# A change to a kernel

A Trainium2 kernel in raw Bass. Each change is traced through the code before it is run; then its result is given, and at the end why.

## The inputs

From the reference program:

~~~python
kernel_name = 'mk_adj_ffn_d2_adj_r2_dc3b48'
~~~

The reference program's inputs, by name, type and shape:

~~~text
x: float32 [32, 256, 128]
adj: float32 [32, 256, 256]
L0_gnn_W_rel: float32 [128, 128]
L0_gnn_b_rel: float32 [128]
L0_gnn_W_root: float32 [128, 128]
L0_gnn_ln_gamma: float32 [128]
L0_gnn_ln_beta: float32 [128]
L0_ffn_Wr: float32 [128, 8]
L0_ffn_br: float32 [8]
L0_ffn_W1: float32 [8, 128, 256]
L0_ffn_b1: float32 [8, 256]
L0_ffn_W2: float32 [8, 256, 128]
L0_ffn_b2: float32 [8, 128]
L0_ffn_gamma: float32 [128]
L0_ffn_beta: float32 [128]
L1_gnn_W_t: float32 [128, 128]
L1_gnn_b_t: float32 [128]
L1_gnn_W_h: float32 [128, 128]
L1_gnn_theta: float32 [128, 128]
L1_ffn_router_w: float32 [8, 128]
L1_ffn_w1: float32 [8, 341, 128]
L1_ffn_w2: float32 [8, 128, 341]
L1_ffn_w3: float32 [8, 341, 128]
~~~

## The kernel

This version passes the check below. Parts that the changes do not touch are left out, as marked.

~~~python
import concourse.bass as bass
from concourse import mybir
from contextlib import ExitStack
P = 128
UNROLL = 4
PEEL = 12
LN_EPS = 1e-5
DEG_EPS = 1e-6
def pipeline(eng, count, lag, step, peel=PEEL, until=None, later=None, start=0):
    whole = count // UNROLL
    for n in range(start, peel):
        step(n, n % UNROLL)
    for first, end, do in ((peel, whole * UNROLL, step),) if until is None else ((peel, until, step), (until, whole * UNROLL, later)):
        with eng.Fori(first // UNROLL, end // UNROLL) as g:
            for u in range(UNROLL):
                do(g * UNROLL + u, u)
    for n in range(whole * UNROLL, count + lag):
        do(n, n % UNROLL)
# ... lines 19 to 22 left out
def live(n, lag, count):
    return not isinstance(n, int) or 0 <= n - lag < count
def reused(eng, done, m, depth, per=1):
    if not isinstance(m, int) or m >= depth:
        eng.wait_ge(done, (m - depth + 1) * per)
def build(nc, x, adj, W_rel, b_rel, W_root, g_gamma, g_beta, Wr, br, W1, b1, W2, b2, f_gamma, f_beta,
# ... lines 29 to 32 left out
    AX = mybir.AxisListType
    B, S, D = x.shape
    T = S // P
    NT = B * T
    E, _, F = W1.shape
    FC = F // P
    K = 2
    H = w1.shape[1]
# ... lines 41 to 48 left out
    CAPACITY = float(-(-B * S * 5 // (4 * E)))
    ctx = ExitStack()
    with ctx:
        def sb(name, shape, dt=F32):
            return ctx.enter_context(nc.sbuf_tensor(name, shape, dt))
        def pb(name, shape):
            return ctx.enter_context(nc.psum_tensor(name, shape, F32))
        def sem(name):
            return ctx.enter_context(nc.semaphore(name))
        def dram(name, shape, dt=F32):
            return nc.dram_tensor(name, shape, dt, kind="Internal").ap()
        adjT_dram = dram("adjT_dram", (B, P, T * S))
        X = sb("X", [P, NT, D])
        X0T = sb("X0T", [D, B * S])
        tok_sum = sb("tok_sum", [D, B])
        deg = sb("deg", [P, NT])
        bias1 = sb("bias1", [P, NT])
        rstd1 = sb("rstd1", [P, NT])
# ... lines 67 to 73 stand in the diff
        brel = sb("brel", [P, D])
        ones = sb("ones", [P, P])
        one_S = sb("one_S", [P, P])
        Wr_sb = sb("Wr_sb", [D, E])
        br_b = sb("br_b", [P, E])
        b2_sb = sb("b2_sb", [E, D])
        fgam = sb("fgam", [P, D])
        fbet = sb("fbet", [P, D])
        rank_e = sb("rank_e", [P, E])
        wk = sb("wk", [P, B, K])
# ... lines 84 to 92 stand in the diff
        Wc = sb("Wc", [D, 3, D])
        bt_row = sb("bt_row", [1, D])
        norm = sb("norm", [P, NT])
        w1T = sb("w1T", [D, E, H])
        w3T = sb("w3T", [D, E, H])
# ... lines 98 to 116 left out
        W2b = sb("W2b", [P, 4, K, FC, D])
# ... lines 118 to 121 left out
        AJ = sb("AJ", [P, 4, T, S])
# ... lines 123 to 138 left out
        hT = sb("hT", [D, 4, S])
# ... lines 140 to 142 left out
        st1 = sb("st1", [P, 2, T, 6])
        q1 = sb("q1", [P, 2, T])
        xp = sb("xp", [P, 2, T, D])
# ... lines 146 to 159 stand in the diff
        th = gflat[:, 1024:2048].rearrange("p (a t c) -> p a t c", a=4, t=T)
        dd = wflat[:, 0:512].rearrange("p (a t c) -> p a t c", a=2, t=T)
# ... lines 162 to 170 stand in the diff
        x0flat = X0T[:]
        at = [0]
        def carve(*shape):
# ... lines 174 to 202 left out
        s_id = sem("s_id"); s_ones = sem("s_ones"); s_row = sem("s_row"); s_wg = sem("s_wg"); s_colp = sem("s_colp"); s_col = sem("s_col")
        x_in = [sem(f"x_in{i}") for i in range(4)]
        adj_in = [sem(f"adj_in{i}") for i in range(4)]
        at_ps = sem("at_ps"); at_sb = sem("at_sb"); at_out = [sem(f"at_out{i}") for i in range(4)]
        stat = sem("stat"); pow0 = sem("pow0"); q_rdy = sem("q_rdy")
        ab_a = sem("ab_a"); nb1 = sem("nb1"); f_nb = sem("f_nb"); c_nb = sem("c_nb"); c_nb3 = sem("c_nb3"); z_rdy = sem("z_rdy"); xx_rdy = sem("xx_rdy")
# ... lines 209 to 216 stand in the diff
        s_wc = sem("s_wc"); c_deg = sem("c_deg"); c_norm = sem("c_norm")
        ws_in = sem("ws_in")
        wp_ps = sem("wp_ps"); wp_sb = sem("wp_sb")
        at_in = [sem(f"at_in{i}") for i in range(4)]
        c_st = sem("c_st"); c_q = sem("c_q"); c_pow = sem("c_pow"); c_z = sem("c_z"); c_zt = sem("c_zt"); c_xT = sem("c_xT"); c_p = sem("c_p")
        c_f1 = sem("c_f1"); c_pr = sem("c_pr"); c_hom = sem("c_hom"); c_o = sem("c_o"); c_mn = sem("c_mn"); c_exp = sem("c_exp")
        c_t2 = sem("c_t2"); x3_rdy = sem("x3_rdy"); c_st3 = sem("c_st3"); c_q3 = sem("c_q3"); c_pow3 = sem("c_pow3"); c_z3 = sem("c_z3");
        c_lgp = sem("c_lgp"); c_lg = sem("c_lg")
        qlink = sem("qlink"); q_sub = sem("q_sub"); q_exp = sem("q_exp"); q_M = sem("q_M"); q_rank = sem("q_rank"); q_read = sem("q_read"); q_done = sem("q_done"); q_etab = sem("q_etab")
        pad_out = sem("pad_out"); p_held = sem("p_held"); d_pad = sem("d_pad")
        d_row = sem("d_row"); d_sc = [sem(f"d_sc{i}") for i in range(4)]
        e_in = [sem(f"e_in{i}") for i in range(4)]
        e_xt = sem("e_xt"); e_xT = sem("e_xT"); e_is = sem("e_is"); e_gate = sem("e_gate"); e_dest = sem("e_dest"); e_h = sem("e_h"); e_silu = sem("e_silu"); e_hh = sem("e_hh")
        e_ht = sem("e_ht"); e_hT = sem("e_hT"); e_y = sem("e_y"); e_ys = sem("e_ys"); e_sc = [sem(f"e_sc{i}") for i in range(4)]
        o_in = [sem(f"o_in{i}") for i in range(4)]; o_b = sem("o_b"); o_out = [sem(f"o_out{i}") for i in range(4)]
        z_in = sem("z_in"); z_b = sem("z_b"); z_out = sem("z_out")
        block = ctx.enter_context(nc.Block())
        L_Z, L_ZT, L_HT, L_XX, L_AT, L_HREL, L_CONV, L_X1, L_XP, L_XPT = 1, 2, 3, 3, 4, 4, 5, 6, 7, 8
        LAG1 = L_XPT
# ... lines 236 to 241 stand in the diff
        ROUTE = B // BLOCKS + M_LGC
        GIVEN = NG - 2 * NTB
        N_XT, N_H, N_MUL, N_HT, N_Y, N_SC = 1, 2, 3, 4, 5, 6
        def tiles_beside(n):
            j = 2 * (n - ROUTE)
            return range(j, j + 2 if n < B + LAG4 - 1 else NTB)
        @block.sync
# ... lines 249 to 256 stand in the diff
                    sp.dma_start(raw[:, 0:HC - 1], w[e, 0:(HC - 1) * P].rearrange("(c p) d -> p c d", p=P)).then_inc(ws_in, 16)
                    sp.dma_start(raw[0:HL, HC - 1], w[e, (HC - 1) * P:H]).then_inc(ws_in, 16)
                sp.dma_start(w2_raw[e], w2[e]).then_inc(ws_in, 16)
            def load(n, u):
                if live(n, 0, B):
                    reused(sp, q_rdy, n, 4, per=3)
                    sp.dma_start(tokens(X, n), x[bass.ds(n, 1)].rearrange("o (t p) c -> p (o t) c", p=P)).then_inc(x_in[u], 16)
                m = n - L_ADJ
                if live(n, L_ADJ, B):
                    v = (u - L_ADJ) % 4
                    reused(sp, at_ps, m, 4)
                    sp.dma_start(AJ[:, v], adj[bass.ds(m, 1)].rearrange("o (t p) j -> p (o t) j", p=P)).then_inc(adj_in[v], 16)
                if isinstance(n, int) and n in range(4, 4 + 2 * E, 2):
                    load_raw(n // 2 - 2)
                m = n - L_STORE
                if live(n, L_STORE, B):
                    v = (u - L_STORE) % 4
                    sp.wait_ge(at_sb, m + 1)
                    sp.dma_start(adjT_dram[bass.ds(m, 1)].rearrange("o p f -> p (o f)"), AT[:, v].rearrange("p t i -> p (t i)")).then_inc(at_out[v], 16)
                if live(n, 0, B):
                    if isinstance(n, int) and n == 1:
                        sp.dma_start(Wr_sb[:], Wr).then_inc(s_cst, 16)
                        for i, w in enumerate((theta, W_h, W_t)):
                            sp.dma_start(Wc[:, i], w).then_inc(s_wc, 16)
# ... lines 281 to 286 stand in the diff
                        sp.dma_start(Wg[:, 0], W_rel).then_inc(s_wg, 16)
# ... lines 288 to 303 stand in the diff
                if isinstance(n, int) and n == 4:
                    sp.wait_ge(pad_out, 4)
                if isinstance(n, int) and n >= 4:
                    part = slots_dram[(n - 4) * (NG // 8) * P:(n - 3) * (NG // 8) * P]
                    sp.dma_start(part.rearrange("(g p) c -> p g c", p=P), pad_row[:].unsqueeze(1).to_broadcast([P, NG // 8, ROW])).then_inc(d_pad, 16)
                reused(sp, c_hom, n, 4)
                sp.dma_start(AT[:, u].rearrange("p t i -> p (t i)"), adjT_dram[bass.ds(n, 1)].rearrange("o p f -> p (o f)")).then_inc(at_in[u], 16)
            pipeline(sp, B, 0, load_adjT)
            for u in range(4):
                sp.wait_ge(d_sc[u], 16 * K * (NTB // 4))
# ... lines 314 to 318 left out
            for i in range(2):
                sp.wait_ge(d_sc[i], 16 * K * (NTB // 4 + NTB // 2))
# ... lines 321 to 349 left out
        def _(gp):
            gp.memset(ident[:], 0.0).then_inc(s_ones, 1)
            gp.memset(half[:], -0.5).then_inc(s_ones, 1)
            gp.memset(hrel[:, :, :, D:D + 1], 1.0).then_inc(s_ones, 1)
            gp.memset(ones[:], 1.0).then_inc(s_ones, 1)
            gp.memset(one_S[:], 1.0 / S).then_inc(s_ones, 1)
            gp.iota(rank_e[:], pattern=[[-1, E]], base=E, channel_multiplier=0, allow_small_or_imprecise_dtypes=True).then_inc(s_ones, 1)
# ... lines 357 to 368 left out
            def step(n, u):
                if live(n, 0, B):
                    gp.wait_ge(q_rdy, (n + 1) * 3)
                    gp.tensor_tensor(q[:, u], q[:, u], half[:, 0:4].rearrange("p (a t) -> p a t", a=2), ALU.pow).then_inc(pow0, 1)
                    reused(gp, xx_rdy, n, 4)
                    gp.wait_ge(pow0, n + 1)
                    gp.tensor_tensor(ab[:, u, 0], q[:, u, 0], ones[:, 0:T], ALU.add)
                    gp.tensor_tensor(ab[:, u, 1], q[:, u, 0], nm[:, u], ALU.mult).then_inc(ab_a, 1)
                m = n - L_X1
                if live(n, L_X1, B):
                    gp.wait_ge(q1_rdy, (m + 1) * 2)
                    gp.tensor_tensor(rstd1[:, bass.ds(m * T, T)], q1[:, (u - L_X1) % 2], half[:, 0:T], ALU.pow).then_inc(pow1, 1)
                    gp.wait_ge(pow1, m + 1)
                    gp.tensor_tensor(bias1[:, bass.ds(m * T, T)], rstd1[:, bass.ds(m * T, T)], nm1[:, (u - L_X1) % 2], ALU.mult).then_inc(nb1, 1)
            pipeline(gp, B, LAG1, step)
            gp.wait_ge(c_deg, 1)
# ... lines 385 to 400 stand in the diff
                if live(n, L_SUM, B):
                    reused(gp, x2_rdy, m, 4)
                    gp.tensor_tensor(xbeta[:, (u - L_SUM) % 4], tokens(X, m), fbet[:].unsqueeze(1).to_broadcast([P, T, D]), ALU.add).then_inc(f_xbeta, 1)
# ... lines 404 to 408 left out
            pipeline(gp, B, 0, ffn0)
            def held(done, value, before):
                if not isinstance(before, int) or before > 0:
# ... lines 412 to 444 left out
            def give(n, u, before):
                m = n - N_SC
                if live(n, N_SC, NG):
# ... lines 448 to 450 left out
                    gp.indirect_dma_start(y_dram, bass.IndirectOffsetOnAxis(ap=scatter_i[:, v:v + 1].bitcast(mybir.dt.uint32), axis=0),
                                          YS[:, v], None, bounds_check=K * NT * P - 1, oob_is_err=False).then_inc(e_sc[v], 16)
# ... lines 453 to 463 left out
        def _(act):
            act.wait_ge(s_colp, 1)
            act.activation(cols[:], ps_z[0][:, 0:NROW], ACT.Copy).then_inc(s_col, 1)
            act.wait_ge(s_col, 1)
            def step(n, u):
                m = n - L_XPT
                if live(n, L_XPT, B):
                    act.wait_ge(xp_ps, m + 1)
                    act.activation(X0T[:, bass.ds(m * S, S)], ps_xp[:, 0:S], ACT.Identity, accum_out=tok_sum[:, bass.ds(m, 1)]).then_inc(xp_sb, 1)
                m = n - L_XP
                if live(n, L_XP, B):
                    v = (u - L_XP) % 4
                    act.wait_ge(nb1, m + 1)
                    reused(act, xp_ps, m, 2)
                    for t in range(T):
                        last = act.activation(xp[:, v % 2, t], tile(X, m * T + t), ACT.Identity, scale=rstd1[:, bass.ds(m * T + t, 1)], bias=bias1[:, bass.ds(m * T + t, 1)])
                    last.then_inc(xp_rdy, 1)
                m = n - L_HT
                if live(n, L_HT, B):
                    v = (u - L_HT) % 4
                    act.wait_ge(z_ps, m + 1)
                    reused(act, cv_ps, m, 4)
                    act.activation(hT[:, v], ps_z[v % 2][:, 0:S], ACT.Identity, scale=cols[:, 0:1], bias=cols[:, 1:2]).then_inc(hT_rdy, 1)
                m = n - L_XX
                if live(n, L_XX, B):
                    v = (u - L_XX) % 4
                    act.wait_ge(ab_a, m + 1)
                    reused(act, x1_rdy, m, 4)
                    for t in range(T):
                        last = act.activation(xx[:, v, t], tile(X, m * T + t), ACT.Identity, scale=ab[:, v, 0, t:t + 1], bias=ab[:, v, 1, t:t + 1])
                    last.then_inc(xx_rdy, 1)
                m = n - L_AT
                if live(n, L_AT, B):
                    v = (u - L_AT) % 4
                    act.wait_ge(at_ps, m + 1)
                    reused(act, cv_ps, m, 4)
                    if not isinstance(m, int) or m >= 4:
                        act.wait_ge(at_out[v], (m - v) * 4)
                    act.activation(AT[:, v], ps_at[v % 2][:].rearrange("p (t i) -> p t i", t=T), ACT.Copy).then_inc(at_sb, 1)
                m = n - L_HREL
                if live(n, L_HREL, B):
                    v = (u - L_HREL) % 4
# ... lines 506 to 532 stand in the diff
                    v = (u - L_N) % 4
                    act.wait_ge(f_nb, m + 1)
                    for t in range(T):
                        last = act.activation(yb[:, v, t], yb[:, v, t], ACT.Identity, scale=q[:, v, 0, t:t + 1], bias=nb[:, v, t:t + 1])
                    last.then_inc(f_n, 1)
                if live(n, 0, B):
                    reused(act, f_sum, n, 4, per=2)
                    for t in range(T):
                        last = act.activation(xb[:, u, t], tile(X, n * T + t), ACT.Identity, scale=rstd1[:, bass.ds(n * T + t, 1)], bias=bias1[:, bass.ds(n * T + t, 1)])
                    last.then_inc(f_xn, 1)
                    reused(act, f_y, n, 2)
                    for k in range(K):
                        act.wait_ge(f_h, n * K + k + 1)
                        for c in range(FC):
                            act.activation(gT[:, u % 2, k, c], ps[(u % 2) * K + k][:, c * S:(c + 1) * S], ACT.Gelu,
                                           bias=b1s[:, bass.ds(n, 1), k, c:c + 1].rearrange("p b c -> p (b c)")).then_inc(f_g, 1)
            pipeline(act, B, 0, ffn0)
            def rows_out(j, v, turns):
                if not isinstance(turns, int) or turns > 0:
                    act.wait_ge(d_sc[v], turns * (16 * K))
# ... lines 553 to 555 left out
                act.activation(dispatch_i[:, v], slot[:, one].rearrange("p o k -> p (o k)"), ACT.Copy).then_inc(d_row, 1)
            def route_exp(b):
                of_block = slice(b * NTB, (b + 1) * NTB)
                act.wait_ge(q_sub, b + 1)
                act.activation(R_all[1][:, of_block], R_all[0][:, of_block], ACT.Exp).then_inc(q_exp, 1)
            def gnn1(n, u):
                m = n - M_X3
                if live(n, M_X3, B):
                    act.wait_ge(c_mn, m + 1)
                    reused(act, x3_rdy, m, 2)
                    act.activation(ee[:, (u - M_X3) % 2], mn[:, (u - M_X3) % 2], ACT.Exp).then_inc(c_exp, 1)
# ... lines 567 to 595 left out
                first, second = live(n, M_ZT, B), live(n, M_Z3T, B)
                if first or second:
# ... lines 598 to 603 left out
                    act.activation(turned[:, u % 2, part], ps[0][:, part], ACT.Copy).then_inc(c_xT, 1)
# ... lines 605 to 620 left out
            def ffn1(n, u):
# ... lines 622 to 636 left out
                if live(n, N_HT, NG):
# ... lines 638 to 640 left out
                    act.activation(hhT[:, v % 2].rearrange("p c s -> p (c s)"), ps[5][:, 0:HC * P], ACT.Copy).then_inc(e_hT, 1)
# ... lines 642 to 658 left out
        def _(dve):
# ... lines 660 to 668 left out
            def step(n, u):
# ... lines 670 to 673 left out
                if old:
                    dve.wait_ge(cv_ps, m + 1)
                    dve.tensor_tensor(cv[:, v % 2], pc[:, :, 0:D], brel[:].unsqueeze(1).to_broadcast([P, T, D]), ALU.add).then_inc(cv_bias, 1)
                if new:
                    held(x_in[u], (n - u) * 4 + 16)
                    for t in range(T):
                        dve.bn_stats(st[:, u % 2, t], tile(X, n * T + t)).then_inc(stat, 1)
                if old:
                    dve.wait_ge(cv_bias, m + 1)
                    dve.wait_ge(xx_rdy, m + 1)
                    dve.scalar_tensor_tensor(tokens(X, m), cv[:, v % 2], 0.0, xx[:, v], ALU.max, ALU.add).then_inc(x1_rdy, 1)
# ... lines 685 to 688 left out
                if old:
                    dve.wait_ge(x1_rdy, m + 1)
                    dve.tensor_scalar(deg[:, bass.ds(m * T, T)], pc[:, :, D:D + 1].rearrange("p t o -> p (t o)"), 1.0, None, ALU.mult).then_inc(cv_read, 1)
                    for t in range(T):
                        dve.bn_stats(st1[:, v % 2, t], tile(X, m * T + t)).then_inc(stat1, 1)
# ... lines 694 to 704 left out
                if live(n, L_Z, B):
# ... lines 706 to 708 left out
                    for t in range(T):
                        last = dve.tensor_scalar(z[:, w % 2, t], tile(X, k * T + t), mv[:, w, t, 0:1], q[:, w, 1, t:t + 1], ALU.subtract, ALU.mult)
# ... lines 711 to 716 left out
            pipeline(dve, B, LAG1, step)
            dve.wait_ge(cv_read, B)
            dve.tensor_scalar(norm[:], deg[:], DEG_EPS, None, ALU.add).then_inc(c_deg, 1)
            links = [0]
            def link(ins):
# ... lines 722 to 782 stand in the diff
                v, w = (u - L_SUM) % 4, (u - L_X2) % 4
                py = ps[4 + v % 2].rearrange("p (k t c) -> p k t c", k=K, t=T)
                if new:
                    dve.wait_ge(f_xb, m + 1)
                    dve.wait_ge(f_y, m + 1)
                    dve.scalar_tensor_tensor(yb[:, v], py[:, 0], wk[:, bass.ds(m, 1), 0:1].rearrange("p b k -> p (b k)"), xb[:, v], ALU.mult, ALU.add).then_inc(f_sum, 1)
                if old:
                    dve.wait_ge(f_n, k + 1)
                    dve.tensor_tensor(yb[:, w], yb[:, w], fgam[:].unsqueeze(1).to_broadcast([P, T, D]), ALU.mult).then_inc(f_gm, 1)
                if new:
                    dve.wait_ge(f_sum, m * 2 + 1)
                    dve.scalar_tensor_tensor(yb[:, v], py[:, 1], wk[:, bass.ds(m, 1), 1:2].rearrange("p b k -> p (b k)"), yb[:, v], ALU.mult, ALU.add).then_inc(f_sum, 1)
                if old:
                    dve.wait_ge(f_gm, k + 1)
                    dve.wait_ge(f_xbeta, k + 1)
                    dve.tensor_tensor(tokens(X, k), yb[:, w], xbeta[:, w], ALU.add).then_inc(x2_rdy, 1)
# ... lines 799 to 818 left out
            def route(b):
                def blk(t):
                    return t[:, b * NTB:(b + 1) * NTB]
                R = [blk(r) for r in R_all]
# ... lines 823 to 825 left out
                dve.tensor_tensor(R[0], blk(lgt), oe(v_[0]), ALU.subtract).then_inc(q_sub, 1)
# ... lines 827 to 830 left out
                hot, top = [R[2], R[3]], [v_[2], v_[3]]
# ... lines 832 to 839 left out
                dve.tensor_tensor(R[4], hot[0], hot[1], ALU.add).then_inc(q_M, 1)
# ... lines 841 to 852 left out
                for e in range(E):
                    dve.tensor_tensor_scan(col(R[6], e), ones[:, 0:NTB], col(R[5], e), 0.0, ALU.mult, ALU.add).then_inc(q_read, 1)
# ... lines 855 to 889 left out
            def gnn1(n, u):
# ... lines 891 to 927 left out
                if old:
                    held(x3_rdy, k + 1)
                    for t in range(T):
                        dve.bn_stats(st1[:, w % 2, t], tile(X, k * T + t)).then_inc(c_st3, 1)
# ... lines 932 to 939 left out
                if mid:
                    dve.scalar_tensor_tensor(tokens(X, m), oo[:, v % 2], 0.0, tokens(X, m), ALU.max, ALU.add).then_inc(c_t2, 1)
# ... lines 942 to 946 left out
            for k in range(LAG3):
                ffn0(B + k, k % UNROLL)
                if k == 1:
                    dve.wait_ge(f_y, B)
                    dve.wait_ge(f_xb, B)
# ... lines 952 to 959 left out
            def ffn1(n, u):
                m = n - N_MUL
                if live(n, N_MUL, NG):
# ... lines 963 to 965 left out
                    dve.tensor_tensor(hh[:, v % 2, 0:H], ps[3 + v % 2][:, 0:H], sg[:, v % 2], ALU.mult).then_inc(e_hh, 1)
                m = n - N_XT
                if live(n, N_XT, NG):
# ... lines 969 to 971 left out
                    dve.tensor_copy(xsT[:, v % 2], ps[0][:, 0:P]).then_inc(e_xT, 1)
                    dve.tensor_scalar(isk1[:, v], XS[:, v, D + 2:D + 3], etab[:, bass.ds(m, 1)], None, ALU.is_equal).then_inc(e_is, 1)
                m = n - N_XT
                if live(n, N_XT, NG):
# ... lines 976 to 978 left out
                    dve.scalar_tensor_tensor(dest[:, bass.ds(m, 1)], isk1[:, v], -float(NT * P), XS[:, v, D + 3:D + 4], ALU.mult, ALU.add).then_inc(e_gate, 1)
# ... lines 980 to 987 left out
            def ffn1_and_sum(n, u):
                ffn1(n, u)
                if u == 3:
# ... lines 991 to 996 left out
                    dve.tensor_tensor(z_sum, z_sum, X[:, bass.ds(j * T, T), :].rearrange("p t c -> p (t c)"), ALU.add).then_inc(z_b, 1)
            for u in range(UNROLL):
                ffn1_and_sum(GIVEN + u, u)
            for_more(dve, GIVEN + 4, NG, ffn1_and_sum)
            for n in range(NG, NG + N_SC):
                ffn1(n, n % UNROLL)
            def last_sum(n, u):
# ... lines 1004 to 1006 left out
                dve.tensor_tensor(ya[:, u], ybb[:, u], X[:, bass.ds(n * 4 + NTB, 4), :].rearrange("p t c -> p (t c)"), ALU.add).then_inc(o_b, 1)
            pipeline(dve, NTB // 4, 0, last_sum, peel=4)
# ... lines 1009 to 1015 stand in the diff
            def step(n, u):
                m = n - L_XPT
                if live(n, L_XPT, B):
                    v = (u - L_XPT) % 4
                    pe.wait_ge(xp_rdy, m + 1)
                    reused(pe, xp_sb, m, 1)
                    for t in range(T):
                        last = pe.transpose(ps_xp[:, t * P:(t + 1) * P], xp[:, v % 2, t], ident[:])
                    last.then_inc(xp_ps, 1)
                m = n - L_ZT
                if live(n, L_ZT, B):
                    v = (u - L_ZT) % 4
                    pe.wait_ge(z_rdy, m + 1)
                    reused(pe, hT_rdy, m, 2)
                    for t in range(T):
                        last = pe.transpose(ps_z[v % 2][:, t * P:(t + 1) * P], z[:, v % 2, t], ident[:])
                    last.then_inc(z_ps, 1)
                m = n - L_AT
                if live(n, L_AT, B):
                    v = (u - L_AT) % 4
                    pe.wait_ge(adj_in[v], (m - v) * 4 + 16)
                    reused(pe, at_sb, m, 2)
                    for i in range(T):
                        for j in range(T):
                            last = pe.transpose(ps_at[v % 2][:, j * S + i * P:j * S + (i + 1) * P], AJ[:, v, i, j * P:(j + 1) * P], ident[:])
                    last.then_inc(at_ps, 1)
                m = n - L_HREL
                if live(n, L_HREL, B):
                    v = (u - L_HREL) % 4
                    pe.wait_ge(hT_rdy, m + 1)
                    reused(pe, hr_rdy, m, 1)
                    for t in range(T):
                        last = pe.matmul(ps_hr[:, t * D:(t + 1) * D], hT[:, v, t * P:(t + 1) * P], Wg[:, 0], start=True, stop=True)
                    last.then_inc(hr_ps, 1)
                m = n - L_CONV
                if live(n, L_CONV, B):
                    v = (u - L_CONV) % 4
                    pe.wait_ge(at_sb, m + 1)
                    pe.wait_ge(hr_rdy, m + 1)
                    reused(pe, cv_read, m, 2)
                    for t in range(T):
                        acc = ps_cv[v % 2][:, t * S:t * S + D + 1]
                        for j in range(T):
# ... lines 1059 to 1071 stand in the diff
                    for c in range(HC):
                        h = P if c < HC - 1 else HL
                        pe.transpose(pi[:, c * P:c * P + h], w13_raw[e][0:h, (i * HC + c) * P:(i * HC + c + 1) * P], ident[0:h, 0:h])
                for c in range(HC):
# ... lines 1076 to 1085 stand in the diff
                    reused(pe, f_g, n, 2, per=K * FC)
                    for k in range(K):
                        for c in range(FC):
                            last = pe.matmul(ps[(u % 2) * K + k][:, c * S:(c + 1) * S], W1b[:, u, k, c * P:(c + 1) * P], X0T[:, bass.ds(n * S, S)], start=True, stop=True)
                        last.then_inc(f_h, 1)
                m = n - L_Y
                if live(n, L_Y, B):
                    v = (u - L_Y) % 4
                    pe.wait_ge(f_g, (m + 1) * K * FC)
                    reused(pe, f_sum, m, 2, per=2)
                    for k in range(K):
# ... lines 1097 to 1102 left out
            def ranks(b):
# ... lines 1104 to 1108 left out
                pe.matmul(ps[1][:, NTB * E:2 * NTB * E], ones[:], chosen, start=True, stop=True).then_inc(q_rank, 1)
            def gnn1(n, u):
                first, second = live(n, M_ZT, B), live(n, M_Z3T, B)
# ... lines 1112 to 1124 left out
                if live(n, M_HOM, B):
# ... lines 1126 to 1129 left out
                    for t in range(T):
                        for j in range(T):
                            last = pe.matmul(ps[6][:, t * D:(t + 1) * D], AT[:, v, j, t * P:(t + 1) * P], hrel[:, v % 2, j, 0:D], start=(j == 0), stop=(j == T - 1))
                    last.then_inc(c_hom, 1)
                m = n - M_LG
                if live(n, M_LG, B):
                    v = (u - M_LG) % 4
# ... lines 1137 to 1143 stand in the diff
                    v = (u - M_P) % 4
                    pp = PS[:, 2 + 2 * (v % 2):4 + 2 * (v % 2)]
                    pe.wait_ge(c_xT, m + 1)
                    reused(pe, c_pr, m, 2)
                    for t in range(T):
                        pe.matmul(pp[:, t, 0:3 * D], turned[:, (u - 1) % 2, t * P:(t + 1) * P], Wc[:].rearrange("p a c -> p (a c)"), start=True, stop=False)
                        last = pe.matmul(pp[:, t, 2 * D:3 * D], ones[0:1, :], bt_row[:], start=False, stop=True)
                    last.then_inc(c_p, 1)
            for k in range(LAG3):
                ffn0(B + k, k % UNROLL)
# ... lines 1154 to 1163 left out
            pe.wait_ge(wp_sb, E)
            pe.wait_ge(wp_sb, E)
            def ffn1(n, u):
# ... lines 1167 to 1178 left out
                if live(n, N_XT, NG):
# ... lines 1180 to 1182 left out
                    pe.transpose(ps[0][:, 0:P], XS[:, v, 0:D], ident[:]).then_inc(e_xt, 1)
# ... lines 1184 to 1192 left out
                if live(n, N_H, NG):
# ... lines 1194 to 1198 left out
                    pe.matmul(ps[3 + v % 2][:, 0:H], xsT[:, v % 2], w3T[:, bass.ds(e_of_h, 1)].rearrange("p o h -> p (o h)"), start=True, stop=True).then_inc(e_h, 1)
# ... lines 1200 to 1218 left out
~~~

## The check

Each version is built for the chip and then run in the instruction-level simulator with its race detector on. The run must end, and the outputs must be finite and agree with the reference within bounds. A version can fail by a data race, a semaphore race, a deadlock, NaN or inf, wrong values, a read of memory that it has not written, or a refusal by the build. The simulator fills memory that was never written with NaN and refuses most reads of bytes that still belong to an earlier tile.

## Change 1, to the kernel above

~~~diff
--- before.py
+++ after.py
@@ -67,7 +67,7 @@
         ident = sb("ident", [P, P])
         hold = sb("hold", [1, 1])
         half = sb("half", [P, NT])
-        NROW = 2 + 16 + 8
+        NROW = 2 + 8
         rows = sb("rows", [NROW, D])
         cols = sb("cols", [D, NROW])
         Wg = sb("Wg", [D, 2, D])
@@ -84,9 +84,13 @@
         eidx = sb("eidx", [P, B, K], mybir.dt.int32)
         b1s = sb("b1s", [P, B, K, FC])
         b2b = sb("b2b", [P, B, D])
-        rv = [sb(f"rv{i}", [P, B]) for i in range(8)]
-        r8 = [sb(f"r8_{i}", [P, E]) for i in range(3)]
-        oh = sb("oh", [P, B, K, E])
+        rt = [sb(f"rt{i}", [B, E]) for i in range(6)]
+        rv = [sb(f"rv{i}", [B, 1]) for i in range(10)]
+        oh = sb("oh", [B, K, E])
+        each_e = sb("each_e", [B, K, B])
+        each_w = sb("each_w", [B, K, B])
+        ohT = sb("ohT", [E, K * B])
+        b1_sb = sb("b1_sb", [E, F])
         wd8 = sb("wd8", [E, B])
         b2w = sb("b2w", [B, D])
         b2w_dram = dram("b2w_dram", (B, D))
@@ -146,14 +150,18 @@
         PS = pb("PS", [P, 8, 512])
         ps = [PS[:, i] for i in range(8)]
         ps_at, ps_cv, ps_z, ps_hr, ps_xp = ps[0:2], ps[2:4], ps[4:6], ps[6], ps[7]
+        turn_ps = [(ps[0], ps[1], ps[4]), (ps[5], ps[6], ps[2])]
         gflat = gT[:].rearrange("p a k c s -> p (a k c s)")
         wflat = W1b[:].rearrange("p a k f -> p (a k f)")
         W13 = 2 * HC * P
-        big = [gflat, wflat, W2b[:].rearrange("p a k c d -> p (a k c d)")]
+        b2flat = b2b[:].rearrange("p b c -> p (b c)")
+        w2flat = W2b[:].rearrange("p a k c d -> p (a k c d)")
         small = [t[:].rearrange("p a t c -> p (a t c)") for t in (xb, yb, xbeta)]
-        per_big, per_small = 8 * S // W13, 4 * T * D // H
-        w13_raw = [big[e // per_big][:, e % per_big * W13:(e % per_big + 1) * W13] for e in range(min(E, 3 * per_big))]
-        w13_raw += [b2b[:].rearrange("p b c -> p (b c)")[:, i * W13:(i + 1) * W13] for i in range(E - len(w13_raw))]
+        per_small = 4 * T * D // H
+        IN_B2B, IN_G = 5, 2
+        w13_raw = [b2flat[:, i * W13:(i + 1) * W13] for i in range(IN_B2B)]
+        w13_raw += [gflat[:, i * W13:(i + 1) * W13] for i in range(IN_G)]
+        w13_raw += [w2flat[:, 2 * K * F:2 * K * F + W13]]
         w2_raw = [small[e // per_small][:, e % per_small * H:(e % per_small + 1) * H] for e in range(E)]
         turned = hT[:].rearrange("p (a b) s -> p a (b s)", a=2)
         het = gflat[:, 0:1024].rearrange("p (a t c) -> p a t c", a=4, t=T)
@@ -162,9 +170,6 @@
         oo = wflat[:, 512:1024].rearrange("p (a t c) -> p a t c", a=2, t=T)
         mn = wflat[:, 1024:1536].rearrange("p (a t c) -> p a t c", a=2, t=T)
         ee = wflat[:, 1536:2048].rearrange("p (a t c) -> p a t c", a=2, t=T)
-        ajflat = AJ[:].rearrange("p a t s -> p (a t s)")
-        rt = [ajflat[:, i * B * E:(i + 1) * B * E].rearrange("p (b e) -> p b e", e=E) for i in range(7)]
-        b2flat = b2b[:].rearrange("p b c -> p (b c)")
         lgt = b2flat[:, 0:NT * E].rearrange("p (t e) -> p t e", e=E)
         SR = NT * E
         R_all = [b2flat[:, SR * (i + 1):SR * (i + 2)].rearrange("p (t e) -> p t e", e=E) for i in range(7)]
@@ -209,8 +214,8 @@
         z_ps = sem("z_ps"); hT_rdy = sem("hT_rdy"); hr_ps = sem("hr_ps"); hr_rdy = sem("hr_rdy")
         cv_ps = sem("cv_ps"); cv_bias = sem("cv_bias"); cv_read = sem("cv_read"); x1_rdy = sem("x1_rdy"); stat1 = sem("stat1"); q1_rdy = sem("q1_rdy"); pow1 = sem("pow1")
         xp_rdy = sem("xp_rdy"); xp_ps = sem("xp_ps"); xp_sb = sem("xp_sb")
-        s_cst = sem("s_cst"); rlink = sem("rlink"); r_g = sem("r_g"); r_lg = sem("r_lg"); r_sub = sem("r_sub"); r_exp = sem("r_exp")
-        r_wd8 = sem("r_wd8"); r_b2 = sem("r_b2"); r_b2w = sem("r_b2w"); r_b2d = sem("r_b2d"); r_b2b = [sem(f"r_b2b{i}") for i in range(2)]; r_done = sem("r_done"); r_eidx = sem("r_eidx")
+        s_cst = sem("s_cst"); rlink = sem("rlink"); route0_ps = sem("route0_ps"); route0_in = sem("route0_in"); r_sub = sem("r_sub"); r_exp = sem("r_exp")
+        r_b2 = sem("r_b2"); r_b2w = sem("r_b2w"); r_b2d = sem("r_b2d"); r_b2b = [sem(f"r_b2b{i}") for i in range(4)]; r_eidx = sem("r_eidx")
         w_in = [sem(f"w_in{i}") for i in range(4)]
         f_h = sem("f_h"); f_g = sem("f_g"); f_y = sem("f_y"); f_xn = sem("f_xn"); f_xb = sem("f_xb"); f_xbeta = sem("f_xbeta")
         f_sum = sem("f_sum"); f_st = sem("f_st"); f_q = sem("f_q"); f_pow = sem("f_pow"); f_n = sem("f_n"); f_gm = sem("f_gm"); x2_rdy = sem("x2_rdy")
@@ -236,6 +241,9 @@
         L_ADJ = 3
         L_STORE = L_ADJ + L_AT + 1
         L_Y, L_SUM, L_N, L_X2 = 1, 2, 4, 5
+        L_B2B = 1
+        PS_LOGITS, PS_LOAD, PS_INDEX, PS_HOT, PS_B1, PS_WEIGHT, PS_DENSE = range(1, 8)
+        IN_PROBS, IN_INDEX, IN_HOT, IN_WEIGHT, IN_DENSE, IN_DENSE_T, IN_DONE = range(1, 8)
         LAG3 = L_X2
         M_Z, M_ZT, M_P, M_PR, M_HOM, M_O, M_X3, M_Z3, M_Z3T, M_LG, M_LGC = 1, 2, 3, 4, 5, 6, 7, 8, 9, 10, 11
         LAG4 = M_LGC
@@ -249,8 +257,7 @@
         def _(sp):
             sp.dma_start(rows[0:1, :], g_gamma.rearrange("(a c) -> a c", a=1)).then_inc(s_row, 16)
             sp.dma_start(rows[1:2, :], g_beta.rearrange("(a c) -> a c", a=1)).then_inc(s_row, 16)
-            sp.dma_start(rows[2:18, :], b1.rearrange("e (f c) -> (e f) c", c=D)).then_inc(s_row, 16)
-            sp.dma_start(rows[18:26, :], router_w).then_inc(s_row, 16)
+            sp.dma_start(rows[2:10, :], router_w).then_inc(s_row, 16)
             def load_raw(e):
                 for i, w in enumerate((w1, w3)):
                     raw = w13_raw[e][:, i * HC * P:(i + 1) * HC * P].rearrange("p (c d) -> p c d", c=HC)
@@ -281,6 +288,7 @@
                         sp.dma_start(bt_row[:], b_t.rearrange("(a c) -> a c", a=1)).then_inc(s_wc, 16)
                         sp.dma_start(br_b[:], br.rearrange("(a c) -> a c", a=1).to_broadcast([P, E])).then_inc(s_cst, 16)
                         sp.dma_start(b2_sb[:], b2).then_inc(s_cst, 16)
+                        sp.dma_start(b1_sb[:], b1).then_inc(s_cst, 16)
                         sp.dma_start(fgam[:], f_gamma.rearrange("(a c) -> a c", a=1).to_broadcast([P, D])).then_inc(s_cst, 16)
                         sp.dma_start(fbet[:], f_beta.rearrange("(a c) -> a c", a=1).to_broadcast([P, D])).then_inc(s_cst, 16)
                     if isinstance(n, int) and n == 0:
@@ -288,16 +296,24 @@
                         sp.dma_start(Wg[:, 1], W_root).then_inc(s_wg, 16)
                         sp.dma_start(brel[:], b_rel.rearrange("(a c) -> a c", a=1).to_broadcast([P, D])).then_inc(s_wg, 16)
             pipeline(sp, B, L_STORE, load, peel=20)
-            sp.wait_ge(wp_ps, 3 * per_big)
             sp.wait_ge(r_eidx, 1)
             def load_experts(n, u):
                 if live(n, 0, B):
+                    if isinstance(n, int) and n == 2:
+                        sp.wait_ge(wp_ps, E)
                     reused(sp, f_y, n, 4)
                     for k in range(K):
                         e = sp.value_load(eidx[0:1, bass.ds(n, 1), k:k + 1].rearrange("p b k -> p (b k)"), min_val=0, max_val=E - 1)
                         sp.dma_start(W1b[:, u, k], W1[bass.ds(e, 1)].rearrange("o d f -> d (o f)")).then_inc(w_in[u], 16)
                         sp.dma_start(W2b[:, u, k], W2[bass.ds(e, 1)].rearrange("o (c p) d -> p (o c) d", p=P)).then_inc(w_in[u], 16)
-            pipeline(sp, B, 0, load_experts)
+                m = n - L_B2B
+                if live(n, L_B2B, B):
+                    v = (u - L_B2B) % 4
+                    if isinstance(n, int) and m == 0:
+                        sp.wait_ge(wp_ps, IN_B2B)
+                        sp.wait_ge(r_b2d, 16)
+                    sp.dma_start(b2b[:, bass.ds(m, 1)].rearrange("p o c -> p (o c)"), b2w_dram[bass.ds(m, 1)].rearrange("o c -> (o c)").unsqueeze(0).to_broadcast([P, D])).then_inc(r_b2b[v], 16)
+            pipeline(sp, B, L_B2B, load_experts)
             for u in range(4):
                 sp.wait_ge(at_out[u], 16 * (B // 4))
             def load_adjT(n, u):
@@ -385,16 +401,10 @@
             gp.tensor_tensor(norm[:], norm[:], half[:], ALU.pow).then_inc(c_norm, 1)
             gp.wait_ge(r_b2w, 1)
             gp.dma_start(b2w_dram, b2w[:]).then_inc(r_b2d, 16)
-            gp.wait_ge(r_b2d, 16)
-            gp.wait_ge(wp_ps, E)
-            for first, end in ((0, 4), (4, B)):
-                gp.dma_start(b2b[:, first:end].rearrange("p b c -> p (b c)"), b2w_dram[first:end].rearrange("b c -> (b c)").unsqueeze(0).to_broadcast([P, (end - first) * D])).then_inc(r_b2b[first // 4], 16)
-            gp.wait_ge(s_cst, 80)
-            gp.wait_ge(r_b2b[0], 16)
+            gp.wait_ge(s_cst, 96)
             def ffn0(n, u):
                 if live(n, 0, B):
-                    if isinstance(n, int) and n == 4:
-                        gp.wait_ge(r_b2b[1], 16)
+                    gp.wait_ge(r_b2b[u], (n - u) * 4 + 16)
                     gp.wait_ge(f_xn, n + 1)
                     gp.tensor_tensor(xb[:, u], xb[:, u], b2b[:, bass.ds(n, 1), :].to_broadcast([P, T, D]), ALU.add).then_inc(f_xb, 1)
                 m = n - L_SUM
@@ -506,27 +516,31 @@
                     act.wait_ge(hr_ps, m + 1)
                     reused(act, cv_ps, m, 2)
                     act.activation(hrel[:, v % 2, :, 0:D], ps_hr[:, 0:S].rearrange("p (t c) -> p t c", t=T), ACT.Copy).then_inc(hr_rdy, 1)
-            pipeline(act, B, LAG1, step)
-            act.wait_ge(r_sub, 1)
-            act.activation(rt[2], rt[1], ACT.Exp).then_inc(r_exp, 1)
-            act.wait_ge(r_sub, 2)
-            act.activation(rt[2], rt[1], ACT.Exp).then_inc(r_exp, 1)
             def turned_out(e):
                 act.wait_ge(wp_ps, e + 1)
-                p1, p3, p2 = ps[2 + e % 2 * 3:5 + e % 2 * 3]
+                p1, p3, p2 = turn_ps[e % 2]
                 act.activation(w1T[:, e], p1[:, 0:H], ACT.Copy)
                 act.activation(w3T[:, e], p3[:, 0:H], ACT.Copy)
                 act.activation(w2T[:, e, 0:HC - 1], p2[:, 0:(HC - 1) * D].rearrange("p (c d) -> p c d", d=D), ACT.Copy)
                 act.activation(w2T[0:HL, e, HC - 1], p2[0:HL, (HC - 1) * D:HC * D], ACT.Copy).then_inc(wp_sb, 1)
-            for e in range(E // 2 + 1):
-                turned_out(e)
+            pipeline(act, B, LAG1 - 2, step)
+            for n in range(B + LAG1 - 2, B + LAG1):
+                turned_out(n - (B + LAG1 - 2))
+                step(n, n % UNROLL)
+            act.wait_ge(r_sub, 1)
+            act.activation(rt[2][:], rt[1][:], ACT.Exp).then_inc(r_exp, 1)
+            turned_out(2)
+            act.wait_ge(r_sub, 2)
+            act.activation(rt[2][:], rt[1][:], ACT.Exp).then_inc(r_exp, 1)
+            turned_out(3)
+            turned_out(4)
             act.wait_ge(r_sub, 3)
-            act.activation(rv[5][:], rv[4][:], ACT.Exp).then_inc(r_exp, 1)
-            for e in range(E // 2 + 1, E):
+            act.activation(rv[6][:], rv[5][:], ACT.Exp).then_inc(r_exp, 1)
+            for e in range(5, E):
                 turned_out(e)
             act.wait_ge(r_b2, 1)
-            act.activation(b2w[:], ps[1][0:B, 0:D], ACT.Copy).then_inc(r_b2w, 1)
-            act.wait_ge(r_done, 1)
+            act.activation(b2w[:], ps[0][0:B, 0:D], ACT.Copy).then_inc(r_b2w, 1)
+            act.wait_ge(route0_in, IN_DONE)
             def ffn0(n, u):
                 m = n - L_N
                 if live(n, L_N, B):
@@ -722,61 +736,54 @@
                 links[0] += 1
                 ins.then_inc(rlink, 1)
                 dve.wait_ge(rlink, links[0])
-            def over_e(v):
-                return v.unsqueeze(2).to_broadcast([P, B, E])
-            def over_b(v):
-                return v.unsqueeze(1).to_broadcast([P, B, E])
-            dve.wait_ge(s_cst, 80)
-            dve.wait_ge(xp_sb, B)
-            dve.tensor_tensor(rt[0], over_e(tok_sum[:]), over_b(Wr_sb[:]), ALU.mult).then_inc(r_g, 1)
-            dve.wait_ge(r_lg, 1)
-            lg = ps[0][:, 0:B * E].rearrange("p (b e) -> p b e", e=E)
-            link(dve.tensor_tensor(rt[0], lg, over_b(br_b[:]), ALU.add))
+            dve.wait_ge(s_cst, 96)
+            dve.wait_ge(route0_ps, PS_LOGITS)
+            link(dve.scalar_tensor_tensor(rt[0][:], ps[7][0:B, 0:E], 1.0 / S, br_b[0:B, :], ALU.mult, ALU.add))
             def softmax(src, dst, nth):
                 link(dve.tensor_reduce(rv[0][:], src, AX.X, ALU.max))
-                dve.tensor_tensor(rt[1], src, over_e(rv[0][:]), ALU.subtract).then_inc(r_sub, 1)
+                dve.tensor_scalar(rt[1][:], src, rv[0][:], None, ALU.subtract).then_inc(r_sub, 1)
                 dve.wait_ge(r_exp, nth)
-                link(dve.tensor_reduce(rv[0][:], rt[2], AX.X, ALU.add))
+                link(dve.tensor_reduce(rv[0][:], rt[2][:], AX.X, ALU.add))
                 link(dve.reciprocal(rv[1][:], rv[0][:]))
-                link(dve.tensor_tensor(dst, rt[2], over_e(rv[1][:]), ALU.mult))
-            softmax(rt[0], rt[3], 1)
-            link(dve.tensor_reduce(r8[0][:], rt[3].rearrange("p b e -> p e b"), AX.X, ALU.add))
-            link(dve.tensor_scalar(r8[1][:], r8[0][:], float(S), None, ALU.mult))
-            link(dve.reciprocal(r8[0][:], r8[1][:]))
-            link(dve.tensor_scalar(r8[2][:], r8[0][:], CAPACITY, 1.0, ALU.mult, ALU.min))
-            link(dve.tensor_tensor(rt[0], rt[3], over_b(r8[2][:]), ALU.mult))
-            softmax(rt[0], rt[3], 2)
-            def first_max(w, top, key, hot):
-                link(dve.tensor_reduce(top, w, AX.X, ALU.max))
-                link(dve.tensor_tensor(key, w, over_e(top), ALU.is_equal))
-                link(dve.tensor_tensor(key, key, over_b(rank_e[:]), ALU.mult))
-                link(dve.tensor_reduce(rv[7][:], key, AX.X, ALU.max))
-                link(dve.tensor_tensor(hot, key, over_e(rv[7][:]), ALU.is_equal))
+                link(dve.tensor_scalar(dst, rt[2][:], rv[1][:], None, ALU.mult))
+            softmax(rt[0][:], rt[3][:], 1)
+            dve.sem_inc(route0_in, 1)
+            dve.wait_ge(route0_ps, PS_LOAD)
+            link(dve.reciprocal(rt[4][:], ps[7][0:B, E:2 * E]))
+            link(dve.tensor_scalar(rt[4][:], rt[4][:], CAPACITY / S, 1.0, ALU.mult, ALU.min))
+            link(dve.tensor_tensor(rt[0][:], rt[3][:], rt[4][:], ALU.mult))
+            softmax(rt[0][:], rt[3][:], 2)
             for k in range(K):
-                first_max(rt[3], rv[2 + k][:], rt[4], oh[:, :, k])
-                link(dve.tensor_scalar(rv[6][:], rv[7][:], -1.0, float(E), ALU.mult, ALU.add))
-                link(dve.tensor_copy(eidx[:, :, k:k + 1].rearrange("p b k -> p (b k)"), rv[6][:]))
+                link(dve.tensor_reduce(rv[2 + k][:], rt[3][:], AX.X, ALU.max))
+                link(dve.scalar_tensor_tensor(rt[4][:], rt[3][:], rv[2 + k][:], rank_e[0:B, :], ALU.is_equal, ALU.mult))
+                link(dve.tensor_reduce(rv[4][:], rt[4][:], AX.X, ALU.max))
+                link(dve.tensor_scalar(oh[:, k], rt[4][:], rv[4][:], None, ALU.is_equal))
                 if k == 0:
-                    link(dve.scalar_tensor_tensor(rt[3], oh[:, :, k], -2.0, rt[3], ALU.mult, ALU.add))
-            dve.tensor_tensor(rv[4][:], rv[3][:], rv[2][:], ALU.subtract).then_inc(r_sub, 1)
-            dve.sem_inc(r_eidx, 1)
+                    link(dve.scalar_tensor_tensor(rt[3][:], oh[:, k], -2.0, rt[3][:], ALU.mult, ALU.add))
+                link(dve.tensor_scalar(each_e[:, k], ident[0:B, 0:B], rv[4][:], None, ALU.mult))
+            dve.sem_inc(route0_in, 1)
+            dve.tensor_tensor(rv[5][:], rv[3][:], rv[2][:], ALU.subtract).then_inc(r_sub, 1)
+            dve.wait_ge(route0_ps, PS_INDEX)
+            dve.tensor_scalar(eidx[:].rearrange("p b k -> p k b"), ps[7][:, 64:64 + K * B].rearrange("p (k b) -> p k b", k=K), -1.0, float(E), ALU.mult, ALU.add).then_inc(r_eidx, 1)
+            dve.wait_ge(route0_ps, PS_HOT)
+            dve.tensor_copy(ohT[:], ps[7][0:E, 128:128 + K * B]).then_inc(route0_in, 1)
             dve.wait_ge(r_exp, 3)
-            link(dve.tensor_scalar(rv[6][:], rv[5][:], 1.0, None, ALU.add))
-            link(dve.reciprocal(rv[7][:], rv[6][:]))
-            w_of = [wk[:, :, k:k + 1].rearrange("p b k -> p (b k)") for k in range(K)]
-            link(dve.tensor_copy(w_of[0], rv[7][:]))
-            link(dve.tensor_tensor(w_of[1], rv[5][:], rv[7][:], ALU.mult))
-            link(dve.tensor_tensor(rt[4], oh[:, :, 0], over_e(w_of[0]), ALU.mult))
-            link(dve.tensor_tensor(rt[5], oh[:, :, 1], over_e(w_of[1]), ALU.mult))
-            link(dve.tensor_tensor(rt[4], rt[4], rt[5], ALU.add))
-            link(dve.tensor_tensor(rt[5][0:E], rt[4][0:E], ident[0:E, 0:E].unsqueeze(1).to_broadcast([E, B, E]), ALU.mult))
-            dve.tensor_reduce(wd8[:], rt[5][0:E], AX.X, ALU.add).then_inc(r_wd8, 1)
-            b1c = cols[:, 2:18].rearrange("p (e c) -> p c e", c=FC)
-            for k in range(K):
-                for c in range(FC):
-                    link(dve.tensor_tensor(rt[6], oh[:, :, k], over_b(b1c[:, c]), ALU.mult))
-                    link(dve.tensor_reduce(b1s[:, :, k, c:c + 1].rearrange("p b c -> p (b c)"), rt[6], AX.X, ALU.add))
-            dve.memset(hold[:], 0.0).then_inc(r_done, 1)
+            link(dve.tensor_scalar(rv[7][:], rv[6][:], 1.0, None, ALU.add))
+            link(dve.reciprocal(rv[8][:], rv[7][:]))
+            link(dve.tensor_tensor(rv[9][:], rv[6][:], rv[8][:], ALU.mult))
+            link(dve.tensor_scalar(each_w[:, 0], ident[0:B, 0:B], rv[8][:], None, ALU.mult))
+            link(dve.tensor_scalar(each_w[:, 1], ident[0:B, 0:B], rv[9][:], None, ALU.mult))
+            dve.sem_inc(route0_in, 1)
+            link(dve.tensor_scalar(rt[4][:], oh[:, 0], rv[8][:], None, ALU.mult))
+            dve.scalar_tensor_tensor(rt[5][:], oh[:, 1], rv[9][:], rt[4][:], ALU.mult, ALU.add).then_inc(route0_in, 1)
+            dve.wait_ge(route0_ps, PS_B1)
+            for c in range(FC):
+                dve.tensor_copy(b1s[:, :, :, c:c + 1].rearrange("p b k o -> p k (b o)"), ps[7][:, 256 + c * K * B:256 + (c + 1) * K * B].rearrange("p (k b) -> p k b", k=K))
+            dve.wait_ge(route0_ps, PS_WEIGHT)
+            link(dve.tensor_copy(wk[:].rearrange("p b k -> p k b"), ps[7][:, 384:384 + K * B].rearrange("p (k b) -> p k b", k=K)))
+            dve.wait_ge(route0_ps, PS_DENSE)
+            dve.tensor_copy(wd8[:], ps[7][0:E, 448:448 + B]).then_inc(route0_in, 1)
+            dve.memset(hold[:], 0.0).then_inc(route0_in, 1)
             def ffn0(n, u):
                 m, k = n - L_SUM, n - L_X2
                 new, old = live(n, L_SUM, B), live(n, L_X2, B)
@@ -1009,7 +1016,7 @@
         @block.tensor
         def _(pe):
             pe.wait_ge(s_id, 1)
-            pe.wait_ge(s_row, 64)
+            pe.wait_ge(s_row, 48)
             pe.transpose(ps_z[0][:, 0:NROW], rows[:], ident[0:NROW, 0:NROW]).then_inc(s_colp, 1)
             pe.wait_ge(s_col, 1)
             pe.wait_ge(s_wg, 48)
@@ -1059,13 +1066,13 @@
                             pe.matmul(acc, AT[:, v, j, t * P:(t + 1) * P], hrel[:, v % 2, j], start=(j == 0), stop=False)
                         last = pe.matmul(ps_cv[v % 2][:, t * S:t * S + D], hT[:, v, t * P:(t + 1) * P], Wg[:, 1], start=False, stop=True)
                     last.then_inc(cv_ps, 1)
-            pipeline(pe, B, LAG1, step)
-            pe.wait_ge(r_g, 1)
-            pe.matmul(ps[0][:, 0:B * E], one_S[:], rt[0].rearrange("p b e -> p (b e)"), start=True, stop=True).then_inc(r_lg, 1)
-            pe.wait_ge(cv_read, B)
-            pe.wait_ge(ws_in, 16 * 5 * E)
-            for e in range(E):
-                p1, p3, p2 = ps[2 + e % 2 * 3:5 + e % 2 * 3]
+            def turn(e):
+                if e == 0:
+                    pe.wait_ge(ws_in, 16 * 5 * E)
+                    pe.wait_ge(at_sb, B)
+                    pe.wait_ge(hr_rdy, B)
+                    pe.wait_ge(cv_read, B - 1)
+                p1, p3, p2 = turn_ps[e % 2]
                 if e >= 2:
                     pe.wait_ge(wp_sb, e - 1)
                 for i, pi in enumerate((p1, p3)):
@@ -1076,10 +1083,40 @@
                     h = P if c < HC - 1 else HL
                     last = pe.transpose(p2[0:h, c * D:(c + 1) * D], w2_raw[e][:, c * P:c * P + h], ident[:])
                 last.then_inc(wp_ps, 1)
-            pe.wait_ge(r_wd8, 1)
-            pe.matmul(ps[1][0:B, 0:D], wd8[:], b2_sb[:], start=True, stop=True).then_inc(r_b2, 1)
+            pipeline(pe, B, LAG1 - 3, step)
+            for n in range(B + LAG1 - 3, B + LAG1):
+                turn(n - (B + LAG1 - 3)) if n < B + LAG1 - 1 else None
+                step(n, n % UNROLL)
+            pe.wait_ge(xp_sb, B)
+            pe.wait_ge(s_cst, 96)
+            pe.matmul(ps[7][0:B, 0:E], tok_sum[:], Wr_sb[:], start=True, stop=True).then_inc(route0_ps, 1)
+            turn(2)
+            pe.wait_ge(route0_in, IN_PROBS)
+            pe.matmul(ps[7][0:B, E:2 * E], ones[0:B, 0:B], rt[3][:], start=True, stop=True).then_inc(route0_ps, 1)
+            turn(3)
+            turn(4)
+            pe.wait_ge(route0_in, IN_INDEX)
+            pe.matmul(ps[7][:, 64:64 + K * B], ones[0:B, :], each_e[:].rearrange("p k b -> p (k b)"), start=True, stop=True).then_inc(route0_ps, 1)
+            for k in range(K):
+                last = pe.transpose(ps[7][0:E, 128 + k * B:128 + (k + 1) * B], oh[:, k], ident[0:B, 0:B])
+            last.then_inc(route0_ps, 1)
+            turn(5)
+            pe.wait_ge(route0_in, IN_HOT)
+            for c in range(FC):
+                last = pe.matmul(ps[7][:, 256 + c * K * B:256 + (c + 1) * K * B], b1_sb[:, c * P:(c + 1) * P], ohT[:], start=True, stop=True)
+            last.then_inc(route0_ps, 1)
+            pe.wait_ge(route0_in, IN_WEIGHT)
+            pe.matmul(ps[7][:, 384:384 + K * B], ones[0:B, :], each_w[:].rearrange("p k b -> p (k b)"), start=True, stop=True).then_inc(route0_ps, 1)
+            pe.wait_ge(route0_in, IN_DENSE)
+            pe.transpose(ps[7][0:E, 448:448 + B], rt[5][:], ident[0:B, 0:B]).then_inc(route0_ps, 1)
+            turn(6)
+            turn(7)
+            pe.wait_ge(route0_in, IN_DENSE_T)
+            pe.wait_ge(wp_sb, E)
+            pe.matmul(ps[0][0:B, 0:D], wd8[:], b2_sb[:], start=True, stop=True).then_inc(r_b2, 1)
             pe.wait_ge(r_b2w, 1)
             pe.wait_ge(cv_read, B)
+            pe.wait_ge(route0_in, IN_DONE)
             def ffn0(n, u):
                 if live(n, 0, B):
                     pe.wait_ge(w_in[u], (n - u) * 16 + 64)
@@ -1137,7 +1174,7 @@
                     pe.wait_ge(c_xT, m + M_Z3T - M_ZT + 1)
                     reused(pe, c_lg, m, 1)
                     for t in range(T):
-                        last = pe.matmul(ps[7][:, t * E:(t + 1) * E], turned[:, (u - 1) % 2, S + t * P:S + (t + 1) * P], cols[:, 18:26], start=True, stop=True)
+                        last = pe.matmul(ps[7][:, t * E:(t + 1) * E], turned[:, (u - 1) % 2, S + t * P:S + (t + 1) * P], cols[:, 2:10], start=True, stop=True)
                     last.then_inc(c_lgp, 1)
                 m = n - M_P
                 if live(n, M_P, B):
~~~

### Trace

1. Hunks in order.
- NROW goes 26→10. Routing tiles become [B,E], [B,1] or [B,K,E], and each_e, each_w, ohT and b1_sb are added.
- turn_ps is new. The raw experts sit in b2b (5), gT (2) and W2b (1).
- Semaphores become route0_ps, route0_in and r_b2b[4].
- SP loads the router rows and b1. The b2b broadcast moves from GpSimd to SP, one DMA per sample.
- GpSimd waits for r_b2b[u].
- ACT and PE interleave `turned_out`/`turn` with the last steps and the routing.
- DVE routing runs on B partitions, with bank ps[7] as the exchange.
- The logits use cols 2:10.

2. Constants. 16 b1 rows at FC=2 give E=8, F=256. The layout implies D=128, S=256, and B=32 is consistent with ps[7]: columns 0:16, 64:128, 128:192, 256:384, 384:448, 448:480. These do not overlap and stay within 512. s_row has 3 DMAs = 48. s_cst has Wr, br, b2, b1, fgam, fbet = 96. Both waits match.

3. Raw space, with HC=3 and W13=768. b2b holds 5*768=3840 of 4096. gT holds 1536 of 4096. W2b starts at 2*K*F=1024 and ends at 1792 of 2048, which is slots 2 and 3. Do the expert loads overwrite it? n=0 and n=1 fill slots 0 and 1; at n=2 `sp.wait_ge(wp_ps, E)` closes it. b2b is overwritten after `wp_ps, IN_B2B` and `r_b2d, 16`. gT and xb are written by ACT only after all `turned_out` calls. SBUF use shrinks overall: small tiles replace [P,B,K,E] and the rv tiles, and b1_sb adds 1 KiB.

4. Banks of the early turns. turn(0) comes before PE step B+5 and takes ps[0], ps[1], ps[4]. `at_sb, B` frees 0 and 1; `hr_rdy, B` implies every hT read, so 4 and 5 are free, and 6 as well. `cv_read, B - 1` frees ps[2], since sample 31 uses ps[3]. These waits need only ACT step B+3 and DVE step B+4, so they are reachable. turn(2) waits for wp_sb 1, so its banks have been read.

5. Deadlock in the interleave? PE step B+7 needs xp_rdy 32 and xp_sb 31, both from ACT step B+6, which of the turned_out calls comes after turned_out(0) alone, hence needs turn(0). Then logits → r_sub 1 → exp. turn(2) needs wp_sb 1. LOAD → r_sub 2; ACT passes turned_out(2) first and turn(2) is already issued. turn(3) and turn(4) need wp_sb 2 and 3. INDEX needs exp 2, then r_sub 3. turn(5) needs wp_sb 4. turn(7) needs wp_sb 6, and turned_out(5) needs only exp 3 before it. No cycle.

6. Counts. route0_in: PROBS 1, INDEX 2, ohT copy 3, WEIGHT 4, rt[5] 5, wd8 6, memset 7. route0_ps in PE order: logits 1, load 2, index 3, transposes 4, b1 5, weight 6, dense 7. Each matches its name. Every `sem_inc` follows a `link` wait, so the earlier DVE work is complete.

7. Arithmetic. `1.0 / S` scales the summed logits. `CAPACITY / S` times the reciprocal of the load equals the old formula. ones[0:B] against a diagonal broadcasts each sample's value. eidx = E − key, with key E−e. b1_sb.T @ ohT gives [P, K*B]. Values agree, and both matmul operands start at partition 0.

8. Same bank on two engines. PE issues the INDEX matmul with route0_ps=3 and, with no wait after it, `pe.transpose(ps[7][0:E, 128 + k * B:...` for k=0,1. DVE at route0_ps≥3 reads `ps[7][:, 64:64 + K * B]`. Does anything hold PE? `pe.wait_ge(route0_in, IN_INDEX)` is before the matmul, and r_eidx goes to SP only. The columns differ, but bank 7 and quadrant 0 are the same. The Trainium skill's PSUM page says any two engines on one bank × quadrant at the same time raise PSUM_COLLISION, disjoint columns included, and that reads come back wrong.

9. It recurs. After route0_ps=5 DVE copies b1s from columns 256 on, while PE needs only route0_in≥4, already incremented by DVE before its B1 wait, to write 384:448. PE then writes 448:480 once route0_in≥5, also already given. Later reads of ps[7] by DVE face those writes too. By contrast, the first two exchanges are ordered: PE's LOAD write needs IN_PROBS, and INDEX needs IN_INDEX, both after the DVE reads.

10. r_b2b. DMA m goes out at SP step m+1, and DMA m+4 on the same semaphore at step m+5, after f_y≥m+2. f_y of sample m+1 waits by `reused(pe, f_sum, m, 2, per=2)` for f_sum of samples up to m−1. For m=0, DMA 4 needs f_y≥2, and sample 1 has no f_sum wait. So GpSimd's wait `r_b2b[0] >= 16` for sample 0 is not ordered before DMA 4's increments. The Trainium skill's DMA page warns that two in-flight DMAs on one semaphore can fill each other's count. Lines 1097 to 1102 are left out, so an extra wait there cannot be excluded. The printed lines leave a possible semaphore race, met later than step 8.

11. Other moved reads. W1b/W2b reuse still waits for f_y. GpSimd's dropped wp_ps wait is covered by f_xn. rt[3] is rewritten only after PS_LOAD. wk and b1s are complete before IN_DONE, awaited by ACT and PE.

12. Weighing. Values, counts and progress close. Two ordering gaps remain. The bank-7 overlap between PE's transposes and DVE's eidx read comes first and is left open by the program on every run. What weakens this is that disjoint columns may be tolerated if only bytes are tracked. The forecast is a data race in the form of a PSUM bank conflict on ps[7].

Verdict before the run: it fails with a data race (chance of passing: 45 in 100).

### Result

The version failed with a data race.

~~~text
PsumBankConflict: PSUM bank conflict (core 0): DVE READ(PS) and the earlier PE WRITE(PS) both use PSUM bank 7, partitions 0-31, and nothing orders them: the earlier instruction is PE instruction #563 and engine DVE is only synchronized with PE instructions through #561.
Prior Instruction I-9211 :  PE Matmult out=[dt.float32@PS_set+3744:[[4096, 8], [1, 32]]] in=[dt.float32@ident_set:[[128, 32], [1, 32]], dt.float32@oh_set+8:[[16, 32], [1, 8]]] start_tensor_calc=True stop_tensor_calc=True is_transpose=True tile_size=(32, 32) tile_position=(0, 0)  update:S[route0_ps]++1
Current Instruction I-6029 : DVE TensorScalarPtr wait:S[route0_ps]>=3 out=[dt.int32@eidx_set:[[64, 128], [1, 2], [2, 32]]] in=[dt.float32@PS_set+3648:[[4096, 128], [1, 64]], -1, 8] op0=AluOpType.mult reverse0=False op1=AluOpType.add reverse1=False apply_transpose=False is_tensor_scalar_addr=False is_scalar_tensor_tensor=False is_tensor_tensor_scan=False negate_second_output=False  update:S[r_eidx]++1
~~~

## Trying a fix

Steps 8 and 9 found it: PE #563 is the oh transpose writing bank 7, while DVE's eidx read at `route0_ps` 3 covers PE only through #561. The b1s and wk reads slip likewise; step 10's `r_b2b` reuse also needs `f_xb`.

~~~diff
--- before.py
+++ after.py
@@ -313,4 +313,5 @@
                         sp.wait_ge(wp_ps, IN_B2B)
                         sp.wait_ge(r_b2d, 16)
+                    reused(sp, f_xb, m, 4)
                     sp.dma_start(b2b[:, bass.ds(m, 1)].rearrange("p o c -> p (o c)"), b2w_dram[bass.ds(m, 1)].rearrange("o c -> (o c)").unsqueeze(0).to_broadcast([P, D])).then_inc(r_b2b[v], 16)
             pipeline(sp, B, L_B2B, load_experts)
@@ -764,5 +765,5 @@
             dve.sem_inc(route0_in, 1)
             dve.tensor_tensor(rv[5][:], rv[3][:], rv[2][:], ALU.subtract).then_inc(r_sub, 1)
-            dve.wait_ge(route0_ps, PS_INDEX)
+            dve.wait_ge(route0_ps, PS_HOT)
             dve.tensor_scalar(eidx[:].rearrange("p b k -> p k b"), ps[7][:, 64:64 + K * B].rearrange("p (k b) -> p k b", k=K), -1.0, float(E), ALU.mult, ALU.add).then_inc(r_eidx, 1)
             dve.wait_ge(route0_ps, PS_HOT)
@@ -777,5 +778,5 @@
             link(dve.tensor_scalar(rt[4][:], oh[:, 0], rv[8][:], None, ALU.mult))
             dve.scalar_tensor_tensor(rt[5][:], oh[:, 1], rv[9][:], rt[4][:], ALU.mult, ALU.add).then_inc(route0_in, 1)
-            dve.wait_ge(route0_ps, PS_B1)
+            dve.wait_ge(route0_ps, PS_DENSE)
             for c in range(FC):
                 dve.tensor_copy(b1s[:, :, :, c:c + 1].rearrange("p b k o -> p k (b o)"), ps[7][:, 256 + c * K * B:256 + (c + 1) * K * B].rearrange("p (k b) -> p k b", k=K))
~~~

DVE reads eidx and ohT after count 4, and PE's b1 write needs `IN_HOT`, signalled after both. DVE gives counts 4 and 5 before waiting for 7, so no cycle arises, and bank 7 has no later routing write. `f_xb` at least m - 3 puts DMA m after sample m - 4's wait and needs only earlier DMAs. The main risk is a hidden fault in left-out lines or in the interleaved turns. Chance of passing: 80 in 100.

The patched version passed the check.

The pass confirms that the three hunks together satisfy the check; none was tested alone, and the patched version was not run on a chip. Waiting for `PS_HOT` and `PS_DENSE` cures the bank overlaps. It gives up reading `eidx` during the transposes and `b1s` during the later writes. `pe.wait_ge(r_eidx, 1)` before the transposes could mend the first pair instead. That `r_b2b` "also needs `f_xb`" rests on left-out lines 1097 to 1102.

## Why change 1 failed

The deciding rule comes from the message and from the Trainium skill's PSUM page: different engines must not touch one bank × quadrant at once, even at disjoint columns. A chip could raise PSUM_COLLISION and read wrong indices (not run there).

Before the change, `eidx`, `b1s` and `wk` were computed from SBUF. DVE read the logits in `ps[0]`, while the following turns wrote banks 2 to 7.

The trace in hindsight. Step 8 decided it, naming the exact pair; the message also confirms B=32 and E=8.

One number is false. Step 3 says "gT holds 1536 of 4096"; the earlier `8 * S // W13` and the `gT[:, u % 2, k, c]` indexing give 2*2*2*256 = 2048. The two regions still fit. HC=3 in that step rested on left-out lines.

Step 12's doubt that "disjoint columns may be tolerated" is settled: they are not.

Step 9's overlaps for the `b1s` and `wk` reads recount correctly, and the patched version orders them. Its "Later reads of ps[7] by DVE face those writes too" is too wide: the `wd8` read waits for `PS_DENSE`, after PE's last routing write to the bank, so only the `wk` read is meant rightly. Step 10's finding on the `r_b2b` reuse holds on the printed lines, apart from the unseen ones it names. The patched version closes it with `reused(sp, f_xb, m, 4)`; no run shows that failure alone.

To carry over. When several small PE results are packed into one PSUM bank, check for each semaphore value that releases a DVE read whether PE may already issue its next write to that bank and quadrant, whatever the columns. Where one semaphore serves a ring of DMAs, check that the next DMA's increments are ordered after the consumer's wait for the previous one, or after the increments that this wait counted.
